# A change to a kernel

A Trainium2 kernel in Tile for eight cores. Each change is traced through the code before it is run; then its result is given, and at the end why.

## The kernel

This version passes the check below. Parts that the changes do not touch are left out, as marked.

~~~python
import numpy as np
from concourse import bass, mybir
from concourse.libnrt import PhysicalAddress, get_dma_mask_from_physical, logical_to_physical_core_id
FP32 = mybir.dt.float32
BF16 = mybir.dt.bfloat16
I32 = mybir.dt.int32
ACT = mybir.ActivationFunctionType
ALU = mybir.AluOpType
AX = mybir.AxisListType
NB = 8
S = 198
D = 192
H = 12
NE = 64
T = 99
# ... lines 16 to 20 left out
NXT, NAT, NX2T, NV, NX2, NPB, NQK, NE_, NXR = 3, 2, 3, 4, 5, 4, 2, 3, 3
TAILW, LOADW = 0.1, 0.027000000000000007
IMAGE_PRIO = (-2030, -1903, -1624, -1475, -1303, -1120, -909, -531, -162, -1669)
NAME_PRIO = {"E": 2189, "ET": -3045, "ETe": -4260, "Ee": 62, "L": -407, "O": -755, "P0": -428, "P1": -155, "Q": 456, "V":
             -1072, "X": 199, "XT": -970, "at": -605, "bn": 394, "c0": -6180, "c1": -2691, "ck0": -128, "ck1": -5340,
             "ck2": -4625, "cke": 2910, "ckf": 1986, "gev": 2687, "gtr": -1518, "h": 7647, "h2": 297, "k": 149, "nrm":
             -1345, "p": 198, "pev": 2839, "phn": 466, "ptr": -4196, "qab": -828, "r8a": 8353, "r8b": -72, "rn": -2796,
             "rs": 275, "s0": -87, "s1": -1073, "sel": 2678, "sq": -593, "sum": 3057, "tr": 137, "tre": -390, "v": -734,
# ... lines 29 to 35 stand in the diff
            "L0_ffn_b1": (c, None), "L0_ffn_b2": (c, None), "L0_ffn_ln_g": (c, None), "L0_ffn_ln_b": (c, None)}
def kernel(tc, ins, outs):
    nc = tc.nc
    PE, V, A, G, SP = nc.tensor, nc.vector, nc.scalar, nc.gpsimd, nc.sync
# ... lines 40 to 43 left out
    with top:
        const = top.enter_context(tc.tile_pool(name="const", bufs=1))
        keep = top.enter_context(tc.tile_pool(name="keep", bufs=1))
        wpool = top.enter_context(tc.tile_pool(name="wpool", bufs=1))
        w1 = wpool.tile([128, NL, 384], BF16, name="w1")
        w1b = wpool.tile([128, NL, 384], BF16, name="w1b")
        w2 = wpool.tile([128, NL, 3, D], BF16, name="w2")
        b1T = wpool.tile([128, NL, 3], BF16, name="b1T")
        h = keep.tile([128, NB, 2, D], FP32, name="h")
        xsd = keep.tile([128, 8, 2, NL, 96], BF16, name="xsd")
        ET = keep.tile([128, 8, NB, S], BF16, name="ET")
# ... lines 55 to 60 stand in the diff
                        compare_op=ALU.is_equal, fill=0.0)
        eps = const.tile([128, 2], FP32, name="eps")
        V.memset(eps[:, 0:1], EPS)
# ... lines 64 to 73 left out
        with pa:
            wp = pa.enter_context(tc.tile_pool(name="wp", bufs=1))
            XT = wp.tile([128, 6, NB, S], BF16, name="XT")
# ... lines 77 to 86 left out
            gb = wp.tile([NL, 2, D], BF16, name="gb")
# ... lines 88 to 90 left out
            one = wp.tile([128, 1], BF16, name="one")
            V.memset(one[:], 1.0)
            zr = wp.tile([128, NB, 2, H], FP32, name="zr")
# ... lines 94 to 101 stand in the diff
                    self.tail = None
            class Image:
                def __init__(self, b):
                    self.b, self.slot, self.users, self.ids, self.ends = b, {}, {}, {}, {}
                    self.nodes, self.takes = [], {}
                def add(self, name, opts, deps, fn, acq=(), rel=()):
                    deps = list(deps) + [self.takes[k] for k in rel if k in self.takes and self.takes[k] not in deps]
                    n = Node(self, name, opts, deps, fn, acq, rel, self.b)
                    for kind, k in acq:
                        self.takes[k] = n
                    for k in rel:
                        self.users[k] = self.users.get(k, 0) + 1
                    self.nodes.append(n)
                    return n
                def __getitem__(self, k):
                    return self.slot[k]
            def list_schedule(images, pools):
                nodes = [n for im in images for n in im.nodes]
                of = {id(im): i for i, im in enumerate(images)}
# ... lines 121 to 129 left out
                for n in nodes:
                    i = of[id(n.img)]
                    n.off = (tail(n) + (30000 if i == 0 else 0) + NAME_PRIO.get(n.name, 0)) * TAILW + IMAGE_PRIO[i]
# ... lines 133 to 139 stand in the diff
                    for n in ready:
                        at, ok = 0, True
                        for kind, _ in n.acq:
                            m = sum(k == kind for k, _ in n.acq)
                            if len(bufs[kind]) < m:
                                ok = False
                                break
                            at = max(at, sorted(bufs[kind])[m - 1][0] + 100)
# ... lines 148 to 150 left out
                        for e, dur in n.opts.items():
                            st_ = max([free[e], at] + [t if de == e else t + LAT[de] for de, t in n.seen])
                            fin = st_ + dur + load[e] * LOADW
                            if bf is None or fin < bf[0]:
                                bf = (fin, st_, e, dur)
# ... lines 156 to 159 left out
                    _, n, st_, e, dur = best
                    if e == "P":
                        runs = [r for r in runs if r[1] > st_ - 3400]
# ... lines 163 to 168 stand in the diff
                    load[e] += dur
                    n.got = {}
                    for kind, key in n.acq:
                        f = min(bufs[kind])
                        bufs[kind].remove(f)
                        n.img.ids[key] = (kind, f[1])
                        n.got[key] = pools[kind][f[1]]
                    for key in n.rel:
                        n.img.users[key] -= 1
                        n.img.ends[key] = max(n.img.ends.get(key, 0), n.end)
                        if n.img.users[key] == 0:
                            kind, i = n.img.ids[key]
                            bufs[kind].append((n.img.ends[key], i))
# ... lines 182 to 187 left out
                    order.append(n)
                assert len(order) == len(nodes)
                return order
            early = pa.enter_context(tc.tile_pool(name="early", bufs=1))
            xTs = [early.tile([128, 2, S], BF16, name=f"xT{i}") for i in range(NXT)]
            aTs = [early.tile([128, 2, S], BF16, name=f"aT{i}") for i in range(NAT)]
            x2Ts = [(early.tile([128, S], BF16, name=f"x2Ta{i}"), early.tile([128, S], BF16, name=f"x2Tb{i}")) for i in range(NX2T)]
            vs = [early.tile([128, 2, H, 17], BF16, name=f"v{i}") for i in range(NV)]
            x2s = [early.tile([128, 2, 193], BF16, name=f"x2{i}") for i in range(NX2)]
            for t in xTs + aTs:
                G.memset(t[96:128], 0.0)
                G.memset(t[96:97, 1], 1.0)
            for t in vs:
                G.memset(t[0:T, :, :, 16:17], 1.0)
            for t in x2s:
                G.memset(t[0:T, :, 192:193], 1.0)
            with tc.tile_pool(name="ld", bufs=1) as ld, \
                    tc.tile_pool(name="ldp", bufs=2, space=bass.MemoryType.PSUM) as ldp:
                for t in (wa, wpr):
                    G.memset(t[96:128], 0.0)
                xr = ld.tile([112, 16, 672], BF16, name="xr")
                xsrc = x[:, :, :, :].rearrange("b (i r) w c -> (b i) r (w c)", r=16)
                SP.dma_start(out=xr[:, 0:8, :], in_=xsrc[:, 0:8, :])
                SP.dma_start(out=xr[:, 8:16, :], in_=xsrc[:, 8:16, :])
                wr0 = ld.tile([96, 2, 768], BF16, name="wr0")
                wr = ld.tile([96, 2, 768], BF16, name="wr")
                SP.dma_start(out=wr0[:], in_=ins["L0_tok_W"][:, :].rearrange("(k p) f -> p k f", p=96))
                SP.dma_start(out=pr[:], in_=ins["L0_ffn_phi"][:, :, :].rearrange("n p d -> (n p) d").rearrange("(j q) d -> q j d", q=128))
                pp = ld.tile([128, 2, D], BF16, name="pp")
                pq = ld.tile([128, 2, D], BF16, name="pq")
                pe_in = ins["L0_tok_pos_embed"]
                G.memset(pq[:], 0.0)
                tb = ins["L0_tok_b"][:]
                for o_, i_ in ((pp[0:1, 0, :], ins["cls_tok"][0, :, :]),
# ... lines 222 to 231 left out
                    SP.dma_start(out=o_, in_=i_)
                G.memset(XT[:, :, :, 0:2], 0.0)
                xp = ld.tile([112, 2, 14, 384], BF16, name="xp")
                xv = xr[:].rearrange("q (a r) (w s) -> q a w r s", a=2, w=14)
                xd = xp[:].rearrange("q a w (r s) -> q a w r s", r=8)
                G.tensor_tensor(pos[0:T], pp[0:T], pq[0:T], ALU.add)
                n = 0
                for half in range(2):
                    for w0, w1_ in ((0, 4), (4, 8), (8, 14)):
                        V.tensor_copy(xd[:, half, w0:w1_], xv[:, half, w0:w1_])
                    for wq in range(7):
                        ps = ldp.tile([128, 2, 3, 112], BF16, name="psx", tag="x", bufs=5)
# ... lines 244 to 246 left out
                        for wi in range(2):
                            w = 2 * wq + wi
                            dst = XT[:, 3 * half:3 * half + 3, :, 2 + w:S:14]
                            src = ps[:, wi].rearrange("p c (b i) -> p c b i", b=NB)
                            (A.copy if n % 5 in (0, 2, 4) else V.tensor_copy)(dst, src)
                            n += 1
                V.tensor_copy(wr[:].rearrange("q k (s c) -> q k s c", c=3), wr0[:].rearrange("q k (c s) -> q k s c", c=3))
                for k3 in range(2):
                    ps = ldp.tile([128, 3, D], BF16, name="pst", tag="t", bufs=3)
                    for k in range(3):
                        for i in range(2):
                            c0 = 128 * (3 * k3 + k)
                            PE.transpose(ps[:, k, 96 * i:96 * i + 96], wr[:, i, c0:c0 + 128], ident[0:96, 0:96])
                    V.tensor_copy(WT[:, 3 * k3:3 * k3 + 3, :], ps[:])
            for t in (w1, w1b, w2, b1T):
                V.tensor_copy(t[0:96, 0, 0:1, 0:1] if len(t.shape) == 4 else t[0:96, 0, 0:1], XT[0:96, 0, 0, S - 1:S])
            SP.dma_start(out=w1[:], in_=ins["L0_ffn_w1"][:, 0:128, :].rearrange("e p f -> p e f"))
            for k in range(2):
                SP.dma_start(out=w1b[64 * k:64 * k + 64], in_=ins["L0_ffn_w1"][:, 128:192, :].rearrange("e p f -> p e f"))
            SP.dma_start(out=w2[:].rearrange("p e k f -> p e (k f)"),
                         in_=ins["L0_ffn_w2"][:, :, :].rearrange("e (p k) f -> p e (k f)", p=128))
            SP.dma_start(out=b1T[:], in_=ins["L0_ffn_b1"][:, :].rearrange("e (p t) -> p e t", t=3))
            def phase_fast():
                with tc.tile_pool(name="fa", bufs=1) as fa, \
                        tc.tile_pool(name="pB", bufs=1, space=bass.MemoryType.PSUM) as pB:
# ... lines 272 to 278 stand in the diff
                                fa.tile([128, S], BF16, name=f"k0{i}"), fa.tile([64, S], BF16, name=f"k1{i}")) for i in range(NQK)],
                        "E": [fa.tile([128, 2, 1024], BF16, name=f"E{i}") for i in range(NE_)],
                        "xraw": [fa.tile([128, 8, 193], BF16, name=f"xraw{i}") for i in range(NXR)],
                    }
                    junkA = fa.tile([128, D], BF16, name="junkA")
                    junkV = fa.tile([128, D], BF16, name="junkV")
                    scr = fa.tile([128, NB * 2 * H], FP32, name="scr")
                    rn = fa.tile([128, D], FP32, name="rn")
                    m16 = fa.tile([128, 16], BF16, name="m16")
                    sel = fa.tile([128, 8, 16], BF16, name="sel")
                    def copy(e, dst, src):
                        (A.copy if e == "A" else ENG[e].tensor_copy)(dst, src)
                    def f32(t, *shape):
                        n_ = 1
                        for v_ in shape:
                            n_ *= v_
                        names = "xyzw"[:len(shape)]
                        return t[:, 0:n_].rearrange("p (" + " ".join(names) + ") -> p " + " ".join(names), **dict(zip(names, shape)))
                    def b16(t, *shape):
                        n_ = 1
# ... lines 299 to 302 left out
                    pre = Image(0)
# ... lines 304 to 319 left out
                    n_phn = pre.add("phn", {"G": 3038}, [n_rn], lambda e: G.tensor_tensor(
                        pre["phn"][:, :, 0:D], pr[:], rn[:, None, :].to_broadcast([128, 8, D]), ALU.mult), acq=[("xraw", "phn")])
                    n_phi = []
                    for i in range(2):
# ... lines 324 to 338 left out
                        n_ = pre.add("ptr", {"P": 530}, [n_phn], p_tr, acq=[("bank", f"p{i}")], rel=["phn"])
# ... lines 340 to 351 left out
                    def image(b):
# ... lines 353 to 372 left out
                        def to_T(key, src, prev, dst, acq, rel):
                            def tr(e):
# ... lines 375 to 385 left out
                        n_h = im.add("h", {"V": 469}, [n_e], lambda e: V.tensor_tensor(h[0:T, b], f32(im["e"], 2, D)[0:T], pos[0:T], ALU.add), rel=["e"])
                        n_x = layernorm(0, h[0:T, b], n_h, lambda: im["xn"], [("xn", "xn")])
                        n_t = to_T("t1", lambda: im["xn"], n_x, lambda: im["xT"], [("xT", "xT")], ["xn"])
                        n_q, n_k = [], []
                        for gi, (c0, m) in enumerate(((0, 128), (128, 64))):
# ... lines 391 to 395 left out
                            n_ = im.add("Q", {"P": 408}, [n_t] + ([im.takes["qk"]] if gi else []), mm, acq=[("bank", f"q{gi}")] + ([("qk", "qk")] if gi == 0 else []), rel=["xT"])
# ... lines 397 to 411 left out
                        n_ = im.add("V", {"P": 392}, [n_t], mmv, acq=[("bank", "pv"), ("v", "v")], rel=["xT"])
# ... lines 413 to 422 left out
                        for pr_ in range(3):
# ... lines 424 to 430 left out
                            n_ = im.add("s0", {"P": 240}, [n_q[g0 // 4], n_k[g0 // 4]] + ([im.takes["P"]] if g0 else []), mms,
                                        acq=[("bank", f"s{g0}"), ("bank", f"s{g0 + 1}")] + ([("P", "P")] if g0 == 0 else []), rel=["qk"])
# ... lines 433 to 438 left out
                        for w_, (ga, gb_) in enumerate((((0, 4), (1, 5)), ((2,), (3,)))):
# ... lines 440 to 445 left out
                            n_ = im.add("s1", {"P": 204 * w}, n_q + n_k + n_p[0:0], mms1, acq=[("bank", f"u{w_}0"), ("bank", f"u{w_}1")], rel=["qk"])
# ... lines 447 to 464 left out
                        n_o = im.add("O", {"P": 962}, n_p + [n_v], out_, acq=[("bank", "o"), ("at", "at")], rel=["P", "v"])
                        def norm_o(e):
                            ps = f32(im["o"], 2, H, 17)
                            V.reciprocal(zr[0:T, b], ps[0:T, :, :, 16])
                            V.tensor_tensor(im["at"][0:T].rearrange("q t (h d) -> q t h d", h=H), ps[0:T, :, :, 0:16],
                                            zr[0:T, b, :, :, None].to_broadcast([T, 2, H, 16]), ALU.mult)
                        n_a = im.add("at", {"V": 811}, [n_o], norm_o, rel=["o"])
                        im.zr = n_a
                        n_t = to_T("t2", lambda: im["at"], n_a, lambda: im["aT"], [("aT", "aT")], ["at"])
                        def proj(e):
                            for t, (o, n) in enumerate(TOK):
                                for i in range(2):
                                    PE.matmul(f32(im["pp"], 2, D)[0:n, t, :], im["aT"][:, i, o:o + n], wpr[:, i, :], start=(i == 0), stop=(i == 1))
                        n_ = im.add("p", {"P": 392}, [n_t], proj, acq=[("bank", "pp")], rel=["aT"])
                        n_h = im.add("h2", {"V": 469}, [n_], lambda e: V.tensor_tensor(h[0:T, b], f32(im["pp"], 2, D)[0:T], h[0:T, b], ALU.add), rel=["pp"])
                        n_x2 = layernorm(1, h[0:T, b], n_h, lambda: im["x2"], [("x2", "x2")])
                        def trx(e):
                            pt = b16(im["t3"], 2, 2, 100)
                            for t, (o, n) in enumerate(TOK):
# ... lines 484 to 490 stand in the diff
                                copy(e, im["x2T"][k][:].rearrange("d (t n) -> d t n", t=2), pt[:, k, :, 0:T])
                        n_t = im.add("te2", {"V": 336, "A": 432}, [n_], trxe, rel=["t3"])
                        n_E = []
                        for t, (o, n) in enumerate(TOK):
                            def mml(e, t=t, o=o, n=n):
                                x0, x1 = im["x2T"]
                                for j in range(2):
                                    PE.matmul(im[f"l{t}{j}"][0:n], x0[:, o:o + n], phiT0[:, 512 * j:512 * j + 512], start=True, stop=False)
# ... lines 499 to 505 stand in the diff
                                    im["E"][0:n, t, 512 * j:512 * j + 512], im[f"l{t}{j}"][0:n], ACT.Exp, accum_out=zp[0:n, t, j:j + 1]), rel=[f"l{t}{j}"]))
                        def sums(e):
# ... lines 508 to 511 left out
                        for u in range(4):
                            def mmx(e, u=u):
                                ps = f32(im[f"xb{u}"], 2, 256)
                                for v_ in range(2):
                                    c = 128 * (2 * u + v_)
                                    for t, (o, n) in enumerate(TOK):
                                        PE.matmul(ps[:, v_, 0:193], im["E"][0:n, t, c:c + 128], im["x2"][0:n, t, :], start=(t == 0), stop=(t == 1))
                            n_ = im.add("X", {"P": 396}, [n_E[u // 2], n_E[2 + u // 2]] + ([im.takes["xraw"]] if u else []), mmx, acq=[("bank", f"xb{u}")] + ([("xraw", "xraw")] if u == 0 else []), rel=["E", "x2"])
                            n_ = im.add("xr", {"A": 373, "V": 467}, [n_], lambda e, u=u: copy(
                                e, im["xraw"][:, 2 * u:2 * u + 2, :], f32(im[f"xb{u}"], 2, 256)[:, :, 0:193]), rel=[f"xb{u}"])
                            for j in (2 * u, 2 * u + 1):
                                def sq_(e, j=j):
                                    src = im["xraw"][:, j, 0:D]
# ... lines 525 to 529 left out
                        for q in range(2):
# ... lines 531 to 536 left out
                            n_ = im.add("ET", {"P": 408}, [n_E[q], n_E[2 + q]], mmt, acq=[("bank", f"y{q}")], rel=["E"])
# ... lines 538 to 540 left out
                            V.tensor_copy(z, im["xraw"][:, :, D])
# ... lines 542 to 548 left out
                        n_xs = []
                        for q in range(2):
                            def scale(e, q=q):
                                xr_ = im["xraw"]
                                if e == "G":
                                    G.tensor_tensor(xr_[:, 4 * q:4 * q + 4, 0:D], xr_[:, 4 * q:4 * q + 4, 0:D],
# ... lines 555 to 558 left out
                            n_xs.append(im.add("xs", {"G": 1422, "V": 716}, [n_r], scale))
                        for i in range(2):
                            r = (slice(0, 128), slice(64 * (b // 2 % 2), 64 * (b // 2 % 2) + 64))[i]
                            def mmxt(e, i=i, r=r):
# ... lines 563 to 569 stand in the diff
                        return im
                    ims = [image(b) for b in range(NB)]
                    chk = Image(NB - 1)
                    def in_range(k, zt, lo, hi):
                        ax = " ".join("xyz"[:len(zt.shape) - 2])
                        zf = zt.rearrange("p b " + ax + " -> p (b " + ax + ")")
                        for m, (lim, op) in enumerate(((lo, ALU.is_ge), (hi, ALU.is_le))):
                            V.tensor_scalar(scr[:, 0:zf.shape[1]], zf, lim, 0.0, op, ALU.add, accum_out=bad[:, 2 * k + m:2 * k + m + 1])
                    good = fa.tile([128, 1], BF16, name="good")
                    gs = fa.tile([128, 1], FP32, name="gs")
                    c0 = chk.add("ck0", {"V": 700}, [im.zr for im in ims], lambda e: in_range(0, zr[:], SAFE_LO, SAFE_HI))
                    c1 = chk.add("ck1", {"V": 297}, [im.zc for im in ims], lambda e: in_range(1, zc[:], SAFE_LO, SAFE_HI))
                    def verdict(e):
                        in_range(2, zd[:], ZD_LO, ZD_HI)
                        V.tensor_reduce(gs[:], bad[:], AX.X, ALU.add)
                        V.tensor_scalar(good[:], gs[:], 2.0 * NB * (2 * H + 8 + 2) - 0.5, None, ALU.is_ge)
                    c2 = chk.add("ck2", {"V": 795}, [c0, c1] + [im.zd for im in ims], verdict)
                    c3 = chk.add("ckf", {"P": 60}, [c2], lambda e: PE.matmul(chk["f"][0:1, 0:1], good[:], one[:], start=True, stop=True), acq=[("bank", "f")])
                    chk.add("cke", {"V": 70}, [c3], lambda e: V.tensor_copy(flag[:], chk["f"][0:1, 0:1]), rel=["f"])
                    everything = [pre] + ims + [chk]
                    order = list_schedule(everything, pools)
                    ET_ = mybir.EngineType
                    with tc.manual_schedule(engines={ET_.PE, ET_.Activation, ET_.DVE, ET_.Pool}):
                        for n in order:
                            n.img.slot.update(n.got)
# ... lines 595 to 624 stand in the diff
                        cnt[0] += 1
                        s6 = st.tile([128, 2, 6], FP32, name="s6")
                        for t in range(2):
# ... lines 628 to 636 left out
                    def to_T(dst, src, ev):
                        ps = pT.tile([96, 2, 2, 100], BF16, name="psT", tag="b")
                        for t, (o, n) in enumerate(TOK):
# ... lines 640 to 642 left out
                    def image(b):
# ... lines 644 to 651 left out
                        xT = xTs[b % NR]
# ... lines 653 to 675 left out
                        P0, P1 = P0s[b % NP], P1s[b % NP]
                        P1v = P1[:].rearrange("k (u g c) q -> k u g (c q)", u=2, g=4)
                        P0f, P1f = P0[:].rearrange("k h q -> k (h q)"), P1[:].rearrange("k h q -> k (h q)")
                        for hh in range(H):
# ... lines 680 to 682 left out
                            for t, (o, n) in enumerate(TOK):
                                nk = o + n
                                s0 = pS.tile([128, 512], FP32, name="s0", tag="b")
# ... lines 686 to 698 left out
                                V.tensor_copy(P0[0:T, hh, o:o + n], pt[0:T, 0, 0:n])
                                if t == 1:
                                    PE.transpose(pt[0:T, 1, 0:n], pq_[0:n, T:S], ident[0:n, 0:n])
                                    V.tensor_copy(P1[0:T, hh, :], pt[0:T, 1, 0:n])
                        yield
                        yield "p"
                        ps = pM.tile([128, 2, H, 17], FP32, name="psO", tag="b")
                        for hh in range(H):
                            PE.matmul(ps[:, 0, hh, :], P0f[0:T, hh * S:hh * S + 128], vt[0:T, 0, hh, :], start=True, stop=True)
                        for hh in range(H):
                            PE.matmul(ps[:, 1, hh, :], P0f[0:T, hh * S + T:hh * S + T + 128], vt[0:T, 0, hh, :], start=True, stop=False)
                            PE.matmul(ps[:, 1, hh, :], P1f[0:T, hh * T:hh * T + 128], vt[0:T, 1, hh, :], start=False, stop=True)
                        at = sb.tile([128, 2, D], BF16, name="at")
                        V.reciprocal(zr[0:T, b], ps[0:T, :, :, 16])
                        V.tensor_tensor(at[0:T].rearrange("q t (h d) -> q t h d", h=H), ps[0:T, :, :, 0:16],
                                        zr[0:T, b, :, :, None].to_broadcast([T, 2, H, 16]), ALU.mult)
                        yield
                        aT = aTs[b % NR]
                        yield "p"
                        yield "p"
# ... lines 719 to 725 stand in the diff
                        V.tensor_tensor(h[0:T, b], ps[0:T], h[0:T, b], ALU.add)
                        yield from layernorm(x2[0:T, :, 0:D], h[0:T, b])
                        yield
                        x2T = x2Ts[b % NR]
                        yield "p"
                        pt3 = pT.tile([128, 2, 2, 100], BF16, name="psT3", tag="b")
                        for t, (o, n) in enumerate(TOK):
                            PE.transpose(pt3[:, 0, t, 0:n], x2[0:n, t, 0:128], ident[0:n, 0:n])
                            for k in range(2):
                                PE.transpose(pt3[64 * k:64 * k + 64, 1, t, 0:n], x2[0:n, t, 128:192], ident[0:n, 0:n], tile_position=(0, 64 * k))
                        for k in range(2):
                            V.tensor_copy(x2T[k][:].rearrange("d (t n) -> d t n", t=2), pt3[:, k, :, 0:T])
                        yield
                        E = sb.tile([128, 2, 1024], BF16, name="E")
                        zp = st.tile([128, 2, 2], FP32, name="zp")
                        for t, (o, n) in enumerate(TOK):
# ... lines 742 to 761 left out
                        Ed = E
                        Ed = sb.tile([128, 2, 1024], BF16, name="Ed")
                        for j in range(8):
                            ps = pS.tile([128, 512], FP32, name="psLT", tag="b")
                            r = slice(64 * (j // 4), 64 * (j // 4) + 64)
                            PE.matmul(ps[:, 0:S], phiT0[:, 128 * j:128 * j + 128], x2T[0][:], start=True, stop=False)
                            PE.matmul(ps[:, 0:S], phiT1[r, 128 * (j % 4):128 * (j % 4) + 128], x2T[1][r], start=False, stop=True, tile_position=(64 * (j // 4), 0))
                            mx = st.tile([128, 1], FP32, name="mx")
                            V.tensor_reduce(mx[:], ps[:, 0:S], AX.X, ALU.max, negate=True)
                            edt = sb.tile([128, S], BF16, name="edt")
                            A.activation(edt[:], ps[:, 0:S], ACT.Exp, bias=mx[:])
                            pt = pT.tile([128, 2, 128], BF16, name="pt2", tag="b")
                            for t, (o, n) in enumerate(TOK):
                                PE.transpose(pt[0:n, t, :], edt[:, o:o + n], ident[:])
                                V.tensor_copy(Ed[0:n, t, 128 * j:128 * j + 128], pt[0:n, t, :])
                        def combine_T(q):
                            pe_ = pT.tile([128, 4, 2, 100], BF16, name="psET", tag="b")
                            for j in range(4):
                                for t, (o, n) in enumerate(TOK):
                                    c = 128 * (4 * q + j)
# ... lines 782 to 788 stand in the diff
                                junk = st.tile([128, D], BF16, name="junk")
                                if j % 2:
                                    V.scalar_tensor_tensor(junk[:], xraw[:, j, 0:D], 1.0, xraw[:, j, 0:D], ALU.mult, ALU.mult, accum_out=ss[:, j:j + 1])
                                else:
                                    A.activation(junk[:], xraw[:, j, 0:D], ACT.Square, accum_out=ss[:, j:j + 1])
                        for u in range(4):
# ... lines 795 to 797 left out
                            for v in range(2):
                                c = 128 * (2 * u + v)
                                for t, (o, n) in enumerate(TOK):
                                    PE.matmul(ps[:, v, 0:193], Ed[0:n, t, c:c + 128], x2[0:n, t, :], start=(t == 0), stop=(t == 1))
                            (V.tensor_copy if u % 2 else A.copy)(xraw[:, 2 * u:2 * u + 2, :], ps[:, :, 0:193])
# ... lines 803 to 805 left out
                        V.tensor_copy(z, xraw[:, :, D])
# ... lines 807 to 811 left out
                        xs = sb.tile([128, 8, D], BF16, name="xs")
                        for j in range(8):
                            V.tensor_scalar(xs[:, j, :], xraw[:, j, 0:D], rs[:, j:j + 1], None, ALU.mult)
                        yield
                        for i in range(2):
# ... lines 817 to 822 left out
                            V.tensor_copy(xsd[r, :, b // 4, :, c:c + 16].rearrange("d r l p -> d l r p"), pst[r])
                            yield "p"
                    for b in range(NB):
                        for _ in image(b):
                            pass
# ... lines 828 to 851 stand in the diff
            early_gelu = fk.tile([128, 1], FP32, name="early_gelu")
# ... lines 853 to 864 stand in the diff
                            V.tensor_scalar(dst[:, l, :], src[:, l, :], gT[:, i, l:l + 1], None, ALU.mult)
                    psb = pY.tile([128, 2, 3], FP32, name="psb", tag="yc")
                    for m in range(2):
                        for t in range(3):
                            PE.matmul(psb[:, m, t:t + 1], w1[:, 2 * q + m, t:384:3], bT[:, 0, 2 * q + m:2 * q + m + 1], start=True, stop=False)
                            PE.matmul(psb[:, m, t:t + 1], w1b[0:64, 2 * q + m, t:384:3], bT[0:64, 1, 2 * q + m:2 * q + m + 1], start=False, stop=True)
                    V.tensor_tensor(bias[:, 2 * q:2 * q + 2], psb[:], b1T[:, 2 * q:2 * q + 2], ALU.add)
                hgs = {}
# ... lines 873 to 880 stand in the diff
                        for m in range(2):
                            for g in range(2):
                                PE.matmul(hp[:, g, m, :], w1g[:, 2 * q + m, t:384:3], xgs[xi][:, :, x0 + m, 32 * g:32 * g + 32], start=(m == 0), stop=False)
                    for t, hp in zip(ts, hps):
                        for m in range(2):
                            for g in range(2):
                                r = slice(64 * g, 64 * g + 64)
                                PE.matmul(hp[:, g, m, :], w1bg[r, 2 * q + m, t:384:3], xgs[xi][r, :, x0 + m, 64:96], start=False, stop=(m == 1), tile_position=(64 * g, 0))
# ... lines 889 to 892 left out
                def down(c, q, r2):
                    yp = pY.tile([128, 2, 256], FP32, name="yp", tag="yp")
                    for v in range(2):
                        r = 2 * r2 + v
                        for t in range(3):
                            for m in range(2):
                                PE.matmul(yp[64 * m:64 * m + 64, v, 0:D], hgs[c, q][:, m, t, 64 * r:64 * r + 64], w2[:, 2 * q + m, t, :], start=(t == 0), stop=(t == 2),
# ... lines 900 to 906 stand in the diff
                    for b in images:
                        yc = pY.tile([128, 2, D], FP32, name="yc", tag="yc")
                        for t, (o, n) in enumerate(TOK):
                            for q in qs:
                                for m in range(2):
                                    PE.matmul(yc[0:n, t, :], ET[:, 2 * q + m, 4 * c + b, o:o + n], Yds[c][q][:, 4 * m + b, :],
                                              start=(q == qs[0] and m == 0), stop=(q == qs[-1] and m == 1))
                        for t, (o, n) in enumerate(TOK):
                            dst = mines[c][0:n, b, t, :] if r == len(ROUNDS[c]) - 1 else h[0:n, 4 * c + b, t, :]
# ... lines 916 to 922 stand in the diff
                        lg0 = arm.logical - arm.logical % 8
                        phys = [logical_to_physical_core_id(lg0 + r, arm.node_id_4, trn_type="TRN2") for r in range(8)]
                        me = arm.logical % 8
                        masks = [0] + [get_dma_mask_from_physical(phys[r], phys[0]) for r in range(1, 8)]
                        if me:
                            to = PhysicalAddress.from_phys(phys[0], node_id=arm.node_id_4)
                            for p in range(NOUT[c]):
                                for b in range(OUT[c][p]):
                                    for t, (o, n) in enumerate(TOK):
                                        cc.remote_dma(every[c][p][me, b, o:o + n, :], mines[c][0:T, starts[p] + b, t, :], remote_sem=sems[p],
                                                      pid=to.pnc, routing_id=to.rid, dma_engine_mask=masks[me])
                        else:
                            if barrier:
                                cc.wait_entry_barrier(synchronizes=[t[:, :, :, :] for t in every[c]])
                            n_inc = 2 * sum(bin(m).count("1") for m in masks)
                            for p in range(NOUT[c]):
                                b0, n = starts[p], OUT[c][p]
                                SP.dma_start(out=out[4 * c + b0:4 * c + b0 + n, :, :].rearrange("b (t q) d -> q (b t) d", t=2),
                                             in_=mines[c][0:T, b0:b0 + n].rearrange("q b t d -> q (b t) d"))
                                cc.wait_inc(sems[p], n_inc * n, acquire=[every[c][p][:, :, :, :]])
                                for r in range(1, 8):
                                    queues[r % len(queues)].dma_start(out=out[NB * r + 4 * c + b0:NB * r + 4 * c + b0 + n, :, :], in_=every[c][p][r, :, :, :])
                ET_ = mybir.EngineType
                seq = [(c, q) for c in range(2) for q in range(NPR)]
                def run(k0, k1):
                    with tc.manual_schedule(engines={ET_.PE, ET_.Activation, ET_.DVE}):
                        if k0 == 0:
                            prep(0)
                            pw = pY.tile([128, 512], FP32, name="pw", tag="yp")
                            for _ in range(7):
# ... lines 953 to 957 left out
                        for k in range(k0, k1):
# ... lines 959 to 963 left out
                            if k + 2 < NPR:
# ... lines 965 to 968 left out
                            give(*seq[k])
                            if k == NPR:
# ... lines 971 to 977 stand in the diff
                        arrived(1, r)
                        combine(1, r)
            with tc.collective(replica_groups=[list(range(8))], shared_outs=allev[NOUT[0]:], sems=NOUT[1]) as cc:
                to_rank0(cc, 1, cc.sems, [ET_.Pool, ET_.SP, ET_.Activation], (SP, A), True)
~~~

## The check

Each version is built for the chip and then run in the instruction-level simulator with its race detector on. The run must end, and the outputs must be finite and agree with the reference within bounds. A version can fail by a data race, a semaphore race, a deadlock, NaN or inf, wrong values, a read of memory that it has not written, or a refusal by the build. The simulator fills memory that was never written with NaN and refuses most reads of bytes that still belong to an earlier tile. Tile gives a tile its slot at its first write; tiles of one tag take their slots in the order in which the code first writes them, while other ready work may be reordered; a deadlock over slots is found when the kernel is built. The race detector takes semaphore waits and drains, with what follows from them, as order. Queue order serves between TensorE's matmuls and transposes, except in the row-tile case below; on another engine it does not order a compute instruction's write after an earlier compute instruction's read, whatever the distance. It also counts as data races, when nothing orders them, two engines on one PSUM bank and 32-partition quadrant, reads included; two matmuls from different row tiles of one tiling mode into one bank and quadrant; and two Pool instructions in which different Q7 cores both read or both write the same 16 partitions, the cores being counted from each operand's start partition. A wait on an engine's compute instruction covers its earlier compute instructions. Most reads of SBUF or PSUM bytes last written under another tensor's name are refused, padding included.

## Change 1, to the kernel above

~~~diff
--- before.py
+++ after.py
@@ -29,7 +29,7 @@
              "xr": 173, "xs": -1245, "xsd": 1029, "zc": -2511}
 OUT = ((2, 2), (2, 2))
 NL = 8
-PIECES = ((0, 0, 1), (0, 1, 2), (0, 2, 3), (0, 3, 4), (1, 0, 2), (1, 2, 4))
+PIECES = tuple((c, q, q + 1) for c in range(2) for q in range(4))
 def input_shard_spec():
     c = ("core_a", "core_b", "hbm")
     return {"x": (c, None, None, None), "L0_ffn_w1": (c, None, None), "L0_ffn_w2": (c, None, None),
@@ -55,6 +55,8 @@
         gT = keep.tile([128, 2, NL], FP32, name="gT")
         bT = keep.tile([128, 2, NL], BF16, name="bT")
         rc = keep.tile([128, NB, 2], FP32, name="rc")
+        Ps = [(keep.tile([128, H, S], BF16, name=f"P0{i}"), keep.tile([128, 16, T], BF16, name=f"P1{i}")) for i in range(NPB)]
+        every = [[nc.dram_tensor(f"every{c}{p}", [8, n, S, D], BF16) for p, n in enumerate(OUT[c])] for c in range(2)]
         ident = const.tile([128, 128], BF16, name="ident")
         V.memset(ident[:], 1.0)
         G.affine_select(ident[:], ident[:], pattern=[[1, 128]], base=0, channel_multiplier=-1,
@@ -94,8 +96,9 @@
             zd = wp.tile([128, NB, 8], FP32, name="zd")
             zc = wp.tile([128, NB, 2], FP32, name="zc")
             LAT = {"P": 197, "A": 175, "V": 140, "G": 150}
-            WEIGHT = {"s0": 0.25, "s1": 0.25, "tr": 0.77, "O": 0.77, "X": 0.77, "ET": 0.77}
+            WEIGHT = {"s0": 0.5, "s1": 0.5, "tr": 0.77, "tr3": 0.77, "O": 0.77, "X": 0.77, "ET": 0.77}
             ENG = {"P": PE, "A": A, "V": V, "G": G}
+            SHAPE = {"s0": (32, 32), "s1": (32, 32), "L": (0, 64), "tr3": (0, 1), "XTb": (1, 1)}
             class Node:
                 def __init__(self, img, name, opts, deps, fn, acq, rel, prio):
                     self.img, self.name, self.opts, self.deps, self.fn, self.acq, self.rel = img, name, opts, deps, fn, acq, rel
@@ -133,7 +136,7 @@
                 free = {"P": 0, "A": 0, "V": 0, "G": 1000}
                 load = {e: 0 for e in "PAVG"}
                 bufs = {k: [(0, i) for i in range(len(v))] for k, v in pools.items()}
-                order, warm, runs = [], False, []
+                order, warm, runs, shape = [], False, [], 0
                 ready = [n for n in nodes if not n.left]
                 while ready:
                     best = None
@@ -163,6 +166,10 @@
                         busy = sum((min(b_, st_) - max(a_, st_ - 3400)) * w_ for a_, b_, w_ in runs) / 3400
                         warm = busy > (0.5 if warm else 0.75)
                         dur = dur if warm else dur * 1.63
+                        first, then = SHAPE.get(n.name, (0, 0))
+                        if first != shape or st_ > free["P"]:
+                            dur += 109
+                        shape = then
                         runs.append((st_, st_ + dur, WEIGHT.get(n.name, 1.0)))
                     n.eng, n.start, n.end = e, st_, st_ + dur
                     free[e] = n.end
@@ -272,7 +279,7 @@
                     banks = [pB.tile([128, 512], FP32, name=f"bk{i}") for i in range(8)]
                     pools = {
                         "bank": banks, "xT": xTs, "aT": aTs, "x2T": x2Ts, "v": vs, "x2": x2s,
-                        "P": [(fa.tile([128, H, S], BF16, name=f"P0{i}"), fa.tile([128, 16, T], BF16, name=f"P1{i}")) for i in range(NPB)],
+                        "P": Ps,
                         "xn": [fa.tile([128, 2, D], BF16, name=f"xn{i}") for i in range(2)],
                         "at": [fa.tile([128, 2, D], BF16, name=f"at{i}") for i in range(2)],
                         "qk": [(fa.tile([128, 2, S], BF16, name=f"qab0{i}"), fa.tile([64, 2, S], BF16, name=f"qab1{i}"),
@@ -484,7 +491,7 @@
                                 PE.transpose(pt[:, 0, t, 0:n], im["x2"][0:n, t, 0:128], ident[0:n, 0:n])
                                 for k in range(2):
                                     PE.transpose(pt[64 * k:64 * k + 64, 1, t, 0:n], im["x2"][0:n, t, 128:192], ident[0:n, 0:n], tile_position=(0, 64 * k))
-                        n_ = im.add("tr", {"P": 290}, [n_x2], trx, acq=[("bank", "t3"), ("x2T", "x2T")], rel=[])
+                        n_ = im.add("tr3", {"P": 310}, [n_x2], trx, acq=[("bank", "t3"), ("x2T", "x2T")], rel=[])
                         def trxe(e):
                             pt = b16(im["t3"], 2, 2, 100)
                             for k in range(2):
@@ -499,7 +506,7 @@
                                 for j in range(2):
                                     r = slice(64 * j, 64 * j + 64)
                                     PE.matmul(im[f"l{t}{j}"][0:n], x1[r, o:o + n], phiT1[r, :], start=False, stop=True, tile_position=(64 * j, 0))
-                            n_ = im.add("L", {"P": 950}, [n_t] + n_phi + ([im.takes["E"]] if t else []), mml,
+                            n_ = im.add("L", {"P": 898}, [n_t] + n_phi + ([im.takes["E"]] if t else []), mml,
                                         acq=[("bank", f"l{t}0"), ("bank", f"l{t}1")] + ([("E", "E")] if t == 0 else []), rel=["x2T"])
                             for j in range(2):
                                 n_E.append(im.add("Ee", {"A": 571}, [n_], lambda e, t=t, n=n, j=j: A.activation(
@@ -563,7 +570,7 @@
                                 pst = b16(im[f"z{i}"], 8, 128)
                                 for j in range(8):
                                     PE.transpose(pst[r, j], im["xraw"][:, j, 128 * i:128 + 64 * i], ident[:], **({"tile_position": (0, r.start)} if i else {}))
-                            n_ = im.add("XT", {"P": 528}, n_xs, mmxt, acq=[("bank", f"z{i}")], rel=["xraw"])
+                            n_ = im.add("XTb" if i else "XT", {"P": 269 if i else 528}, n_xs, mmxt, acq=[("bank", f"z{i}")], rel=["xraw"])
                             c = 64 + 16 * (b % 2) if i else 16 * (b % 4)
                             im.last = im.add("xsd", {"V": 598, "A": 904}, [n_], lambda e, i=i, r=r, c=c: copy(
                                 e, xsd[r, :, b // 4, :, c:c + 16].rearrange("d r l p -> d l r p"), b16(im[f"z{i}"], 8, 8, 16)[r]), rel=[f"z{i}"])
@@ -595,30 +602,17 @@
                             n.fn(n.eng)
             def phase_slow():
                 pre = "s"
-                with tc.tile_pool(name=pre + "sb", bufs=2) as sb, \
+                with tc.tile_pool(name=pre + "sb", bufs=1) as sb, \
                         tc.tile_pool(name=pre + "cst", bufs=1) as cst, \
                         tc.tile_pool(name=pre + "st", bufs=4) as st, \
                         tc.tile_pool(name=pre + "pB", bufs=8, space=bass.MemoryType.PSUM) as pB:
                     pT = pM = pS = pB
                     NR, NP = 2, 1
-                    xTs = [cst.tile([128, 2, S], BF16, name=f"xT{i}") for i in range(NR)]
-                    aTs = [cst.tile([128, 2, S], BF16, name=f"aT{i}") for i in range(NR)]
-                    x2Ts = [(cst.tile([128, S], BF16, name=f"x2Ta{i}"), cst.tile([128, S], BF16, name=f"x2Tb{i}")) for i in range(NR)]
-                    vs = [cst.tile([128, 2, H, 17], BF16, name=f"v{i}") for i in range(NR)]
-                    x2s = [cst.tile([128, 2, 193], BF16, name=f"x2{i}") for i in range(NR + 1)]
                     P0s = [cst.tile([128, H + 1, S], BF16, name=f"P0{i}") for i in range(NP)]
                     P1s = [cst.tile([128, H + 4, T], BF16, name=f"P1{i}") for i in range(NP)]
-                    for t in x2s:
-                        G.memset(t[0:T, :, 192:193], 1.0)
-                    for i in range(NR):
-                        Z = G if i else V
-                        for t in (xTs[i], aTs[i]):
-                            Z.memset(t[96:128], 0.0)
-                            Z.memset(t[96:97, 1], 1.0)
-                        Z.memset(vs[i][0:T, :, :, 16:17], 1.0)
-                        if i < NP:
-                            Z.memset(P0s[i][0:T, H:, :], 0.0)
-                            Z.memset(P1s[i][0:T, H:, :], 0.0)
+                    for i in range(NP):
+                        V.memset(P0s[i][0:T, H:, :], 0.0)
+                        V.memset(P1s[i][0:T, H:, :], 0.0)
                     cnt = [0]
                     def layernorm(dst, src):
                         mv = mvs[cnt[0] % 4]
@@ -719,7 +713,7 @@
                         to_T(aT, at[0:T], V.tensor_copy)
                         yield
                         ps = pM.tile([128, 2, D], FP32, name="psP", tag="b")
-                        x2 = x2s[b % (NR + 1)]
+                        x2 = x2s[b % NR]
                         for t, (o, n) in enumerate(TOK):
                             for i in range(2):
                                 PE.matmul(ps[0:n, t, :], aT[:, i, o:o + n], wpr[:, i, :], start=(i == 0), stop=(i == 1))
@@ -782,7 +776,7 @@
                                     PE.transpose(pe_[:, j, t, 0:n], E[0:n, t, c:c + 128], ident[0:n, 0:n])
                             (A.copy if q else V.tensor_copy)(ET[:, 4 * q:4 * q + 4, b, :].rearrange("s j (t n) -> s j t n", t=2), pe_[:, :, :, 0:T])
                         ss = st.tile([128, 8], FP32, name="ss")
-                        xraw = sb.tile([128, 8, 193], BF16, name="xraw", tag="xraw", bufs=2)
+                        xraw = sb.tile([128, 8, 193], BF16, name="xraw")
                         z = zd[:, b, :]
                         def squares(u):
                             for j in (2 * u, 2 * u + 1):
@@ -828,24 +822,31 @@
             V.memset(zr[:], 1.0)
             V.memset(zc[:], 1.0)
             phase_fast()
+            NPR = NL // 2
+            NQ = len(PIECES)
+            xgs = [Ps[i % 4][1 - i // 4][:].rearrange("p a b -> p (a b)")[:, 0:1536].rearrange("p (r m c) -> p r m c", r=8, m=2) for i in range(NQ)]
+            give_slots = tc.collective(replica_groups=[list(range(8))], shared_outs=xgs, sems=NQ)
+            ca = give_slots.__enter__()
             rv = nc.values_load(flag[0:1, 0:1], min_val=0, max_val=128)
             with tc.If(rv < (200 if FORCE_SLOW else 128)):
                 phase_slow()
-        NPR = NL // 2
+        for i, (c, q0, q1) in enumerate(PIECES):
+            ca.remote_dma_broadcast_einops(xgs[i].rearrange("d r l c -> d r (l c)"), xsd[:, :, c, 2 * q0:2 * q1].rearrange("d s l c -> d s (l c)"),
+                                           remote_sem=ca.sems[i], rearrange="R d S c -> S d R c")
+        for i in range(NQ):
+            ca.wait_inc(ca.sems[i], 16, acquire=[xgs[i]])
+        give_slots.__exit__(None, None, None)
+        xof = {(c, q): (i, 0) for i, (c, q, _) in enumerate(PIECES)}
         ROUNDS = (((0, 1, 2, 3),), ((0, 1, 2), (3,)))
         with tc.tile_pool(name="fb", bufs=2) as fb, tc.tile_pool(name="fk", bufs=1) as fk, \
                 tc.tile_pool(name="pH", bufs=2, space=bass.MemoryType.PSUM) as pH, \
                 tc.tile_pool(name="pY", bufs=2, space=bass.MemoryType.PSUM) as pY:
-            xgs = [fk.tile([128, 8, 2 * (q1 - q0), 96], BF16, name=f"xg{c}{q0}") for c, q0, q1 in PIECES]
-            NQ = len(PIECES)
-            xof = {(c, q): (i, 2 * (q - q0)) for i, (c, q0, q1) in enumerate(PIECES) for q in range(q0, q1)}
             Yds = [[fk.tile([128, 8, D], BF16, name=f"Yd{c}{q}") for q in range(NPR)] for c in range(2)]
             yss = [[fk.tile([128, 8, D], BF16, name=f"ys{c}{q}") for q in range(NPR)] for c in range(2)]
             w1g = fk.tile([128, NL, 384], BF16, name="w1g")
             w1bg = fk.tile([128, NL, 384], BF16, name="w1bg")
             bias = fk.tile([128, NL, 3], FP32, name="bias")
             mines = [fk.tile([128, 4, 2, D], BF16, name=f"mine{c}") for c in range(2)]
-            every = [[nc.dram_tensor(f"every{c}{p}", [8, n, S, D], BF16) for p, n in enumerate(OUT[c])] for c in range(2)]
             b2 = fk.tile([128, NPR, D], BF16, name="b2")
             for k in range(2):
                 SP.dma_start(out=b2[64 * k:64 * k + 64], in_=ins["L0_ffn_b2"][k:NL:2, :][None, :, :].to_broadcast([64, NPR, D]))
@@ -853,12 +854,8 @@
             A.activation(early_gelu[:], eps[:, 0:1], ACT.Gelu)
             allev = [t[:, :, :, :] for c in range(2) for t in every[c]]
             NOUT = [len(o) for o in OUT]
-            with tc.collective(replica_groups=[list(range(8))], shared_outs=[t[:] for t in xgs + Yds[0] + Yds[1]] + allev[0:NOUT[0]],
-                               sems=NQ + 2 * NPR + NOUT[0]) as cc:
-                for i, (c, q0, q1) in enumerate(PIECES):
-                    cc.remote_dma_broadcast_einops(xgs[i][:].rearrange("d r l c -> d r (l c)"),
-                                                   xsd[:, :, c, 2 * q0:2 * q1].rearrange("d s l c -> d s (l c)"),
-                                                   remote_sem=cc.sems[i], rearrange="R d S c -> S d R c")
+            with tc.collective(replica_groups=[list(range(8))], shared_outs=[t[:] for t in Yds[0] + Yds[1]] + allev[0:NOUT[0]],
+                               sems=2 * NPR + NOUT[0]) as cc:
                 def prep(q):
                     for l in (2 * q, 2 * q + 1):
                         for i, (dst, src) in enumerate(((w1g, w1), (w1bg, w1b))):
@@ -873,8 +870,6 @@
                 def up(c, q, *ts):
                     xi, x0 = xof[c, q]
                     if ts[0] == 0:
-                        if x0 == 0:
-                            cc.wait_inc(cc.sems[xi], 16, acquire=[xgs[xi][:]])
                         hgs[c, q] = fb.tile([128, 2, 3, 512], BF16, name="hg")
                     hps = [pH.tile([128, 2, 2, 256], FP32, name="hp") for t in ts]
                     for t, hp in zip(ts, hps):
@@ -900,7 +895,7 @@
                                           tile_position=(0, 64 * m))
                     V.tensor_tensor(yss[c][q][:, 2 * r2:2 * r2 + 2, :], yp[:, :, 0:D], b2[:, q:q + 1, :].to_broadcast([128, 2, D]), ALU.add)
                 def give(c, q):
-                    cc.remote_dma_broadcast_einops(Yds[c][q][:], yss[c][q][:], remote_sem=cc.sems[NQ + NPR * c + q],
+                    cc.remote_dma_broadcast_einops(Yds[c][q][:], yss[c][q][:], remote_sem=cc.sems[NPR * c + q],
                                                    rearrange="R (b p) S d -> S (R p) b d", sizes={"p": 16})
                 def combine(c, r, images=range(4)):
                     qs = ROUNDS[c][r]
@@ -916,7 +911,7 @@
                             V.scalar_tensor_tensor(dst, yc[0:n, t, :], rc[0:n, 4 * c + b, t:t + 1], h[0:n, 4 * c + b, t, :], ALU.mult, ALU.add)
                 def arrived(c, r):
                     for q in ROUNDS[c][r]:
-                        cc.wait_inc(cc.sems[NQ + NPR * c + q], 16, acquire=[Yds[c][q][:]])
+                        cc.wait_inc(cc.sems[NPR * c + q], 16, acquire=[Yds[c][q][:]])
                 def to_rank0(cc, c, sems, engines, queues, barrier):
                     starts = [sum(OUT[c][0:p]) for p in range(NOUT[c])]
                     for arm in tc.SwitchCoreId(engines):
@@ -971,7 +966,7 @@
                                 arrived(0, 0)
                                 combine(0, 0)
                 run(0, NPR + 1)
-                to_rank0(cc, 0, cc.sems[NQ + 2 * NPR:], [ET_.Pool, ET_.SP], (SP,), False)
+                to_rank0(cc, 0, cc.sems[2 * NPR:], [ET_.Pool, ET_.SP], (SP,), False)
                 run(NPR + 1, 2 * NPR)
                 with tc.manual_schedule(engines={ET_.PE, ET_.Activation, ET_.DVE}):
                     for r in range(len(ROUNDS[1])):
~~~

### Trace

1. The diff, in order.
   - PIECES becomes eight entries, one (c, q) each.
   - Ps (four P0/P1 pairs) moves from `fa` to `keep`, and `every` is declared early.
   - WEIGHT, SHAPE and the `shape` state change only the list scheduler's cost model. Names `tr3` and `XTb` and a few durations change.
   - phase_slow uses `sb` bufs=1, the `early` tiles xTs, aTs, x2Ts, vs and x2s, and NR=2.
   - xgs become views of Ps. A collective `ca` with 8 semaphores opens before the If, and its sends and waits follow the If.
   - `fk` loses the xg tiles, `cc` loses NQ semaphores, and indices shift by NQ.

2. PIECES gives (0,0,1)…(1,3,4), so NQ=8 and `xof[c,q]=(i,0)`. `up` reads `xgs[xi][:, :, x0 + m, ...]` with m=0,1, inside l=2. Trips i=0, 5, 7 send `xsd[:, :, c, 2*q0:2*q1]` for (0,0), (1,1), (1,3), that is expert columns 0:2, 2:4, 6:8. Shapes [128, 8, 192] match on both sides.

3. The views are `Ps[i % 4][1 - i // 4]`. For i=0..3 this is P1, 16·99=1584 elements; for i=4..7 it is P0, 12·198=2376. The slice 0:1536 fits both, and r=8, m=2 leaves c=96. All eight views are distinct tensors, and each broadcast fills all 1536 elements under that same name. Unfilled P1 tail bytes are not read by `up`.

4. Could a fast core write a peer's P buffers while the peer still runs attention? `tc.collective(... shared_outs=xgs ...)` comes after `phase_fast()`, so the readiness of these outputs follows the P accesses traced before it. phase_slow has its own `P0s` and `P1s` in `cst`, so the If does not touch xgs after readiness. That closes the remote write.

5. Semaphores: `ca.sems[i]` gets one broadcast and one `wait_inc(..., 16)` each. In `cc`, `give` uses `NPR * c + q`, 0..7; `arrived` uses the same; `to_rank0` takes `cc.sems[2 * NPR:]`, 8 and 9. The count is 2·4+2=10, so none is shared. The per-piece wait removed from `up` is replaced by eight waits before `fk` opens, each with `acquire=[xgs[i]]`.

6. phase_slow on shared tiles: rows 96:128 of xTs and aTs, column 16 of vs and column 192 of x2s are set in the `early` loops, by name. The slow path indexes `b % NR` with NR=2, and lengths are 3, 2, 3, 4, 5. Padding of P0s and P1s still gets a memset, now on V. For x2, two slots serve images run one after another. With bufs=1, E and Ed have different names, so both can be live. No conflict shows.

7. Scheduler: `NAME_PRIO.get(n.name, 0)` tolerates `tr3` and `XTb`, and SHAPE is read with a default. The added `dur` changes only the order, the engine choice and the buffer choice; dependences are still those of `add`. Nothing printed makes a cycle.

8. Space: `Ps` costs per partition 4·(12·198·2 + 16·99·2) = 4·(4752+3168) = 31680 bytes. It formerly lived in `fa`, opened after `ld` closed; now it is live under `ld`, `fa`, phase_slow and `fk`. The `fk` stage loses 4·3072+2·6144=24576, a growth of 7104. The visible tiles there total about 197000, under 212992 (224−16 KiB, which the Trainium skill's SBUF page gives as about 208 KiB usable). The slow stage shrank. The `ld` stage took all 31680 with nothing given up there.

9. The `ld` stage in bytes.
   - `keep`: h 12288, xsd 24576, ET 25344, gT 64, bT 32, rc 64, Ps 31680; sum 94048.
   - `wpool`: 6144+6144+9216+48=21552. Running 115600.
   - `const`, printed: 256+8. Running 115864.
   - `wp`, printed: XT 19008, gb 768, one 2, zr 768, zd 256, zc 64; sum 20866. Running 136730.
   - `early`, with NV=4 and NX2=5: xT 3·792=2376, aT 2·792=1584, x2T 3·792=2376, v 4·816=3264, x2 5·772=3860; sum 13460. Running 150190.
   - `ld`: xr 16·672·2=21504, xp 2·14·384·2=21504, wr0 3072, wr 3072, pp 768, pq 768; sum 50688. Running 200878.

10. That leaves 12114 bytes for tiles declared in left-out lines yet used in printed ones. Their uses bound them: WT is written `3 * k3:3 * k3 + 3` from [128, 3, D], so 6·192·2=2304. pr is filled as eight rows of D, 3072. phiT0 is indexed to 1024 columns and phiT1 to 512, together 3072. wpr is [.., 2, 192], 768. wa feeds Q, K and V, presumably 2·576·2=2304. pos holds 2·192, 768 in BF16 or 1536 in FP32. The sum is 12288 at least, already 174 above the remainder.

11. Is there slack in step 10? Tile sizes are padded: P0 4752→4768, xT 792→800, x2Ta 396→416, v 816→832, x2 772→800, adding a few hundred bytes. flag, bad and mvs are also unseen and add more. All the counted tiles are used during or after `ld`; phiT0 and phiT1 are read by both phases and pr is filled by a DMA under `ld`, so they cannot sit in `fa`. Could w1 or Ps be left out because their first write comes after `ld`? The slot is chosen at first write, but `keep` and `wpool` are open pools around `ld`, so their ranges stay disjoint from it. The widths of wa and pos are the unprinted part, and the usable size is given only approximately.

12. Before the change, the same sum was 31680 lower, about 181.5 thousand bytes, comfortably inside. The trimmed stage is phase_slow, which is not the stage that peaks here.

13. Weighing: the remote write into Ps is the riskiest access and is closed by `shared_outs=xgs` after `phase_fast()`. Semaphore counts and indices agree. What remains is the `ld` stage, which comes out about 1 KiB over usable SBUF, with small uncertainty from the left-out declarations. A space refusal precedes any run, so the forecast is a build refusal for lack of space, held with moderate confidence.

Verdict before the run: the build refuses it (chance of passing: 42 in 100).

### Result

The version was refused by the build.

~~~text
ValueError: Not enough space for pool "ld" with 49.5 kb per partition, max_allocated=0 in MemoryType.SB. There was 47.46875 kb per partition left
Pool allocated at kernel.py:248
~~~

## Trying a fix

Step 9 found this fault. Its 50688 bytes for `ld` are the message's 49.5 kb; 47.46875 kb, or 48608 bytes, were left. `Ps` in `keep` leaves 2080 bytes missing. Placing `wr` in `xp`, dead after the image transposes, frees 3072 bytes and keeps `Ps`.

~~~diff
--- before.py
+++ after.py
@@ -218,5 +218,4 @@
                 SP.dma_start(out=xr[:, 8:16, :], in_=xsrc[:, 8:16, :])
                 wr0 = ld.tile([96, 2, 768], BF16, name="wr0")
-                wr = ld.tile([96, 2, 768], BF16, name="wr")
                 SP.dma_start(out=wr0[:], in_=ins["L0_tok_W"][:, :].rearrange("(k p) f -> p k f", p=96))
                 SP.dma_start(out=pr[:], in_=ins["L0_ffn_phi"][:, :, :].rearrange("n p d -> (n p) d").rearrange("(j q) d -> q j d", q=128))
@@ -240,4 +239,5 @@
                 G.memset(XT[:, :, :, 0:2], 0.0)
                 xp = ld.tile([112, 2, 14, 384], BF16, name="xp")
+                wr = xp[0:96, 0, 0:4, :].rearrange("q (k a) s -> q k (a s)", k=2)
                 xv = xr[:].rearrange("q (a r) (w s) -> q a w r s", a=2, w=14)
                 xd = xp[:].rearrange("q a w (r s) -> q a w r s", r=8)
~~~

`ld` falls to 47616 bytes, 992 below the room reported. The view holds 4·384 = 1536 elements on 96 partitions, exactly the old `wr`, and its copy fills it all before the weight transposes. Tile orders that copy after the earlier reads of `xp`. Left-out lines that might use `xp` later are a small risk. The larger one is a second fault in the collective opened before the If, which the build had not reached. Chance of passing: 73 in 100.

The patched version passed the check.

The run confirms that `ld` now fits and that the change's eight views of `Ps` pass the check; the patched version was not run on a chip. The patch cures the fault for the check. It gives up an overlap: the copy into `wr` waits for earlier reads of those `xp` bytes. Calling `xp` dead guessed at the left-out transposes. `xr`, last read in print by the copies into `xp`, looks like another place.

## Why change 1 failed

A pool must fit in what the pools still open leave: the message states this for `ld`. Before the change `Ps` lived in `fa`, which opens only after `ld` has closed, so the two never counted together and `ld` had 80352 bytes of room, with the padding of each P0 from 4752 to 4768 included. The xg tiles dropped from `fk` help only a later stage.

On a chip. The build refuses this version, so no program exists and nothing reaches a chip.

The trace in hindsight. The forecast was right, for the true cause. Steps 8 to 10 decided it: 31680 bytes held under `ld`, and an `ld` sum that the message confirms exactly.

One number is false. Step 13 says "about 1 KiB over"; the message gives 2080 bytes. Step 10's itemised excess is 174, or 942 with an FP32 `pos`; the padding recounts to 428 for the tiles of step 11 and the `aT` tiles, and to 498 with `eps`, `one` and `b1T`, and the rest lies in tiles not printed or in the usable size, which is known only approximately.

Step 10 rested on left-out declarations, with the width of `wa` guessed ("presumably"), so its "at least" was not secured. The refusal settles the doubt in step 11 about slack. It says nothing of steps 4 to 7; the patched version keeps the code they trace, and it passed.

Two side remarks, one false and one unsupported, did not decide the forecast. Step 6 says that the memset of `P0s` and `P1s` is "now on V", but with NP=1 only i=0 reached it before, and `Z = G if i else V` already gave V. Step 8 says "The slow stage shrank": that holds for the phase's own pools, but the 31680 bytes of `Ps` are now held under that stage too, so the printed lines do not show it shrinking as a whole.

On a chip. The build refuses this version, so no program exists and nothing reaches a chip.

To carry over. When a buffer moves from one pool to another that is open for longer, add up SBUF at every stage it now overlaps, padding included, and not only at the stage where other tiles were given up for it.
